# Hand-synchronised single-core kernel for LayerNorm, the 2×2 prefix-product mixer and the GELU feed-forward, across all five engines

A Trainium2 kernel in raw Bass, reviewed for correctness before it was run.

## The reference

~~~python
import numpy as np
import jax
import jax.numpy as jnp
def _softmax(x, axis=-1):
    return jax.nn.softmax(x, axis=axis)
def _gelu(x):
    return jax.nn.gelu(x, approximate=True)
def _silu(x):
    return jax.nn.silu(x)
def _sigmoid(x):
    return jax.nn.sigmoid(x)
def _layernorm(x, axis=-1, eps=1e-05):
    m = jnp.mean(x, axis=axis, keepdims=True)
    v = jnp.var(x, axis=axis, keepdims=True)
    return (x - m) / jnp.sqrt(v + eps)
def _scatter_add(tgt, idx, src, axis=0):
    return tgt.at[idx].add(src)
def _segment_sum(src, seg, n):
    return jax.ops.segment_sum(src, seg, n)
kernel_name = 'mk_prb_d1_jaxref_r8_82943a'
def setup_inputs(seed: int=0):
    np.random.seed(seed)
    _w = jnp.asarray
    def _L0_attn_setup():
        import jax, jax.numpy as jnp
        import numpy as np
        EPS_RMS = 1.1920929e-07
        def rms_norm(x):
            ms = jnp.mean(jnp.square(x), axis=-1, keepdims=True)
            return x * jax.lax.rsqrt(ms + EPS_RMS)
        def parallel_prefix_matmul(M):
            B, T = (M.shape[0], M.shape[1])
            T_pad = 1 << (T - 1).bit_length()
            if T_pad != T:
                eye = jnp.broadcast_to(jnp.eye(2, dtype=M.dtype), (B, T_pad - T, M.shape[2], 2, 2))
                M = jnp.concatenate([M, eye], axis=1)
            S = M
            stride = 1
            while stride < T_pad:
                prod = jnp.matmul(S[:, stride:], S[:, :T_pad - stride])
                S = jnp.concatenate([S[:, :stride], prod], axis=1)
                stride *= 2
            return S[:, :T]
        key = jax.random.key(seed)
        k1, k2, k3, k4 = jax.random.split(key, 4)
        B, T, D, k = (4, 256, 128, 32)
        x = jax.random.normal(k1, (B, T, D), dtype=jnp.float32)
        W_m = jax.random.normal(k2, (k * 4, D), dtype=jnp.float32) / np.sqrt(D)
        v_vec = jax.random.normal(k3, (k, 2, 1), dtype=jnp.float32) * 0.02
        W_proj = jax.random.normal(k4, (D, k * 2), dtype=jnp.float32) / np.sqrt(k * 2)
        out_scale = jnp.ones((D,), dtype=jnp.float32)
        return {'x': x, 'W_m': W_m, 'v_vec': v_vec, 'W_proj': W_proj, 'out_scale': out_scale}
    _L0_attn_in = _L0_attn_setup()
    def _L0_ffn_setup():
        import jax, jax.numpy as jnp
        import numpy as np
        N_EMBD = 128
        N_STATE = 512
        key = jax.random.key(seed)
        k_x, k_w1, k_b1, k_w2, k_b2 = jax.random.split(key, 5)
        x = jax.random.normal(k_x, (4, 256, N_EMBD), dtype=jnp.float32)
        w1 = jax.random.normal(k_w1, (N_EMBD, N_STATE), dtype=jnp.float32) * (1.0 / np.sqrt(N_EMBD))
        b1 = jax.random.normal(k_b1, (N_STATE,), dtype=jnp.float32) * 0.02
        w2 = jax.random.normal(k_w2, (N_STATE, N_EMBD), dtype=jnp.float32) * (1.0 / np.sqrt(N_STATE))
        b2 = jax.random.normal(k_b2, (N_EMBD,), dtype=jnp.float32) * 0.02
        return {'x': x, 'w1': w1, 'b1': b1, 'w2': w2, 'b2': b2}
    _L0_ffn_in = _L0_ffn_setup()
    _d = {'L0_attn_x': _L0_attn_in['x'], 'L0_attn_W_m': _L0_attn_in['W_m'], 'L0_attn_v_vec': _L0_attn_in['v_vec'], 'L0_attn_W_proj': _L0_attn_in['W_proj'], 'L0_attn_out_scale': _L0_attn_in['out_scale'], 'L0_ffn_w1': _L0_ffn_in['w1'], 'L0_ffn_b1': _L0_ffn_in['b1'], 'L0_ffn_w2': _L0_ffn_in['w2'], 'L0_ffn_b2': _L0_ffn_in['b2']}
    _x0 = _d['L0_attn_x']
    _d['L0_attn_x'] = jax.random.normal(jax.random.fold_in(jax.random.key(seed), 1), (16, 256, 128), dtype=_x0.dtype)
    del _x0
    return _d
def reference(L0_attn_x, L0_attn_W_m, L0_attn_v_vec, L0_attn_W_proj, L0_attn_out_scale, L0_ffn_w1, L0_ffn_b1, L0_ffn_w2, L0_ffn_b2):
    def _L0_attn_ref(x, W_m, v_vec, W_proj, out_scale):
        import jax, jax.numpy as jnp
        import numpy as np
        EPS_RMS = 1.1920929e-07
        def rms_norm(x):
            ms = jnp.mean(jnp.square(x), axis=-1, keepdims=True)
            return x * jax.lax.rsqrt(ms + EPS_RMS)
        def parallel_prefix_matmul(M):
            B, T = (M.shape[0], M.shape[1])
            T_pad = 1 << (T - 1).bit_length()
            if T_pad != T:
                eye = jnp.broadcast_to(jnp.eye(2, dtype=M.dtype), (B, T_pad - T, M.shape[2], 2, 2))
                M = jnp.concatenate([M, eye], axis=1)
            S = M
            stride = 1
            while stride < T_pad:
                prod = jnp.matmul(S[:, stride:], S[:, :T_pad - stride])
                S = jnp.concatenate([S[:, :stride], prod], axis=1)
                stride *= 2
            return S[:, :T]
        B, T, D = x.shape
        k = v_vec.shape[0]
        residual = x
        xn = rms_norm(x)
        M = (xn @ W_m.T).reshape(B, T, k, 2, 2)
        norms = jnp.sqrt(jnp.sum(jnp.square(M), axis=(-2, -1), keepdims=True))
        M = M / jnp.maximum(norms, 1e-06)
        S = parallel_prefix_matmul(M)
        h = jnp.matmul(S, v_vec[None, None]).squeeze(-1)
        h = h.reshape(B, T, k * 2)
        out = h @ W_proj.T
        return residual + out_scale[None, None, :] * out
    def _L0_ffn_ref(x, w1, b1, w2, b2):
        import jax, jax.numpy as jnp
        import numpy as np
        N_EMBD = 128
        N_STATE = 512
        h = jax.nn.gelu(jnp.einsum('bse,eh->bsh', x, w1) + b1, approximate=False)
        return jnp.einsum('bsh,he->bse', h, w2) + b2
    x = L0_attn_x
    xn = _layernorm(x, axis=-1)
    x = x + _L0_attn_ref(xn, L0_attn_W_m, L0_attn_v_vec, L0_attn_W_proj, L0_attn_out_scale) + _L0_ffn_ref(xn, L0_ffn_w1, L0_ffn_b1, L0_ffn_w2, L0_ffn_b2)
    return x
_drawn_inputs = setup_inputs
def setup_inputs(seed=0):
    import zlib
    import numpy as np
    out = dict(_drawn_inputs(seed))
    spreads = {'L0_attn_out_scale': (1.0, 0.6)}
    factors = {'L0_attn_W_m': 8.0,
     'L0_attn_v_vec': 8.0,
     'L0_attn_W_proj': 8.0,
     'L0_ffn_b1': 8.0,
     'L0_ffn_b2': 5.83}
    for name, (base, spread) in spreads.items():
        noise = np.random.default_rng([zlib.crc32(name.encode()), seed]).standard_normal(out[name].shape)
        drawn = base * np.exp(spread * noise) if base else spread * noise
        out[name] = jnp.asarray(drawn.astype(out[name].dtype))
    for name, factor in factors.items():
        out[name] = (out[name] * factor).astype(out[name].dtype)
    return out
~~~

## The kernel

A first version; none has passed the check yet.

The kernel computes x + attn(LN(x)) + ffn(LN(x)) on one core in raw Bass, with every cross-engine and same-engine dependency carried by a named semaphore. Tokens are processed as eight 512-column tiles. The feed-forward input matmul is a three-term float32r hi/lo split, and the mixer's 2×2 matrices are normalised directly from the unscaled projection, with the RMS factor folded into the norm floor. The prefix product is a 16-step scan over 32 segment lanes, followed by a small tree that yields each segment's starting vector. Output banks accumulate the feed-forward and the block-diagonal projection together, and the residual and bias are added on the way out.

~~~python
from contextlib import ExitStack
import concourse.bass as bass
from concourse import mybir
F32 = mybir.dt.float32
F32R = mybir.dt.float32r
ALU = mybir.AluOpType
ACT = mybir.ActivationFunctionType
LN_EPS = 1e-5
RMS_EPS = 1.1920929e-07
NORM_FLOOR = 1e-6
def block_kernel(nc, x, W_m, v_vec, W_proj, out_scale, w1, b1, w2, b2, out):
    B, T, D = x.shape
    K = v_vec.shape[0]
    NH = w1.shape[1]
    P = 128
    G = P // K
    NB = B // G
    NT = T // P
    NJ = NB * NT
    HC = NH // P
    IJ = 4
    CH = G * P
    NP = NJ // 2
    L = 16
    C = T // L
    BH = NB // 2
    S = BH * C
    CT = P // L
    assert (P, G, NJ, D) == (128, 4, 8, 128) and K * G == P and C == 16
    x_v = x.rearrange("(g b) (h p) d -> b h p g d", g=G, p=P)
    out_v = out.rearrange("(g b) (h p) d -> b h p g d", g=G, p=P)
    ctx = ExitStack()
    with ctx:
        def sb(name, shape, dt=F32):
            return ctx.enter_context(nc.sbuf_tensor(name, shape, dt))
        def sem(name):
            return ctx.enter_context(nc.semaphore(name))
        ident = sb("ident", [P, P])
        wmT = sb("wmT", [P, IJ * K])
        w1_sb = sb("w1_sb", [P, NH])
        w1_hi = sb("w1_hi", [P, NH], F32R)
        w1_lo = sb("w1_lo", [P, NH], F32R)
        w2_sb = sb("w2_sb", [P, HC, D])
        b1_sb = sb("b1_sb", [P, HC])
        b2_sb = sb("b2_sb", [P, D])
        wp_rep = sb("wp_rep", [P, 2, D])
        osc_sb = sb("osc_sb", [P, D])
        wp_bd = sb("wp_bd", [P, 2, G * D])
        v_sb = sb("v_sb", [P, 2])
        x_sb = sb("x_sb", [P, NJ, G, D])
        xn = sb("xn", [P, NJ, G, D])
        stats = sb("stats", [P, NJ, G, 6])
        mv = sb("mv", [P, NJ, G, 2])
        sd = sb("sd", [P, NJ, G])
        rstd = sb("rstd", [P, NJ, G])
        nmr = sb("nmr", [P, NJ, G])
        ms_a = sb("ms_a", [P, NJ, G])
        ms_b = sb("ms_b", [P, NJ, G])
        floor = sb("floor", [P, NJ, G])
        xT = sb("xT", [P, 4, CH])
        xT_hi = sb("xT_hi", [P, 4, CH], F32R)
        xT_lo = sb("xT_lo", [P, 4, CH], F32R)
        sq = sb("sq", [P, 2, G, IJ, K])
        sq2 = sb("sq2", [P, 2 * G, 2, K])
        nsq0 = sb("nsq0", [P, 2 * G, K])
        nsq = sb("nsq", [P, 2 * G, K])
        nrm = sb("nrm", [P, 2, G, K])
        winv = sb("winv", [P, 2, G, K])
        Mn = sb("Mn", [P, 2, IJ, G, K])
        MT = sb("MT", [P, 2, L, IJ, S])
        ST = sb("ST", [P, 2, L, 2, 2, S])
        PR = sb("PR", [P, 2, 2, 2, 2, S])
        UP = sb("UP", [P, 2, 2, 2, S // 2])
        UU = sb("UU", [P, 2, 2, S // 2])
        WP = sb("WP", [P, 2, 2, 2, S // 4])
        WW = sb("WW", [P, 2, 2, S // 4])
        HP = sb("HP", [P, 2, 2, S // 2])
        HS = sb("HS", [P, 2, 2, S])
        AP_ = sb("AP_", [P, 2, L, 2, S])
        h = sb("h", [P, 2, 2, BH, T])
        g_sb = sb("g_sb", [P, HC, NJ, CH])
        ps = [ctx.enter_context(nc.psum_tensor(f"bank{i}", [P, CH], F32)) for i in range(8)]
        T_BANK, M_BANK, F_BANK, O_BANK = (0, 1), (2, 3), (4, 5), (6, 7, 0, 1, 2, 3, 4, 5)
        x_loaded = [sem(f"x_loaded{j}") for j in range(NJ)]
        wm_loaded, w1_loaded, w2_loaded = sem("wm_loaded"), sem("w1_loaded"), sem("w2_loaded")
        b_loaded, wp_loaded, v_loaded = sem("b_loaded"), sem("wp_loaded"), sem("v_loaded")
        out_stored = sem("out_stored")
        zeroed, ident_ready = sem("zeroed"), sem("ident_ready")
        bn_done, mv_ready, sd_ready = sem("bn_done"), sem("mv_ready"), sem("sd_ready")
        rstd_ready, nmr_ready, xn_ready = sem("rstd_ready"), sem("nmr_ready"), sem("xn_ready")
        ms_step, floor_ready, resid_ready = sem("ms_step"), sem("floor_ready"), sem("resid_ready")
        resid_half = sem("resid_half")
        xT_done, xT_ready, hi_ready, lo_ready = sem("xT_done"), sem("xT_ready"), sem("hi_ready"), sem("lo_ready")
        m_done, sq_ready = sem("m_done"), sem("sq_ready")
        nsq_step, nsq_ready, nrm_ready = sem("nsq_step"), sem("nsq_ready"), sem("nrm_ready")
        winv_ready, mn_ready = sem("winv_ready"), sem("mn_ready")
        mt_done, mt_ready = sem("mt_done"), sem("mt_ready")
        prod_ready, state_ready = sem("prod_ready"), sem("state_ready")
        seg_step, h_ready = sem("seg_step"), sem("h_ready")
        f1_done, gelu_ready = sem("f1_done"), sem("gelu_ready")
        y_done, y_ready = sem("y_done"), sem("y_ready")
        w1hi_ready, w1_ready = sem("w1hi_ready"), sem("w1_ready")
        bd_zeroed, bd_ready = sem("bd_zeroed"), sem("bd_ready")
        hs_ready = sem("hs_ready")
        block = ctx.enter_context(nc.Block())
        @block.sync
        def _(sp):
            for j in range(NJ):
                sp.dma_start(x_sb[:, j], x_v[j // NT, j % NT]).then_inc(x_loaded[j], 16)
                if j == 1:
                    sp.dma_start(wmT[:, :], W_m).then_inc(wm_loaded, 16)
                    sp.dma_start(w1_sb[:, :], w1).then_inc(w1_loaded, 16)
                if j == 3:
                    sp.dma_start(b1_sb[:, :], b1).then_inc(b_loaded, 16)
            sp.dma_start(b2_sb[:, :], b2.rearrange("(a d) -> a d", a=1).broadcast_to([P, D])).then_inc(b_loaded, 16)
            sp.dma_start(w2_sb[:, :, :], w2.rearrange("(c p) e -> p c e", p=P)).then_inc(w2_loaded, 16)
            sp.dma_start(osc_sb[:, :], out_scale.rearrange("(a d) -> a d", a=1).broadcast_to([P, D])
                         ).then_inc(wp_loaded, 16)
            for g in range(G):
                sp.dma_start(wp_rep[g * K:(g + 1) * K, :, :], W_proj).then_inc(wp_loaded, 16)
                sp.dma_start(v_sb[g * K:(g + 1) * K, :], v_vec.rearrange("k i a -> k (i a)")).then_inc(v_loaded, 16)
            for j in range(NJ):
                sp.wait_ge(y_ready, j + 1)
                sp.dma_start(out_v[j // NT, j % NT], x_sb[:, j]).then_inc(out_stored, 16)
            sp.wait_ge(out_stored, 16 * NJ)
        @block.gpsimd
        def _(pool):
            nc.gpsimd.memset(ident[:, :], 0.0).then_inc(zeroed, 1)
            pool.wait_ge(zeroed, 1)
            nc.gpsimd.affine_select(out=ident[:, :], in_=ident[:, :], compare_op=ALU.not_equal, fill=1.0, base=0,
                                    pattern=[[-1, P]], channel_multiplier=1).then_inc(ident_ready, 1)
            nc.gpsimd.memset(wp_bd[:, :, :], 0.0).then_inc(bd_zeroed, 1)
            for p in range(NP):
                js = slice(2 * p, 2 * p + 2)
                pool.wait_ge(rstd_ready, p + 1)
                nc.gpsimd.tensor_tensor(ms_a[:, js], mv[:, js, :, 1], rstd[:, js], ALU.mult).then_inc(ms_step, 1)
                pool.wait_ge(ms_step, 2 * p + 1)
                nc.gpsimd.tensor_tensor(ms_b[:, js], ms_a[:, js], rstd[:, js], ALU.mult).then_inc(ms_step, 1)
                pool.wait_ge(ms_step, 2 * p + 2)
                nc.gpsimd.tensor_scalar(floor[:, js], ms_b[:, js], NORM_FLOOR * NORM_FLOOR,
                                        RMS_EPS * NORM_FLOOR * NORM_FLOOR, ALU.mult, ALU.add).then_inc(floor_ready, 1)
                for j in (2 * p, 2 * p + 1):
                    pool.wait_ge(xn_ready, j + 1)
                    nc.gpsimd.tensor_tensor(x_sb[:, j], x_sb[:, j], xn[:, j], ALU.add).then_inc(resid_half, 1)
            pool.wait_ge(bd_zeroed, 1)
            pool.wait_ge(wp_loaded, 16 * (1 + G))
            for g in range(G):
                rows = slice(g * K, (g + 1) * K)
                if g == 0:
                    pool.wait_ge(resid_half, NJ)
                else:
                    pool.wait_ge(bd_ready, g)
                nc.gpsimd.tensor_tensor(wp_bd[rows, :, g * D:(g + 1) * D], wp_rep[rows, :, :],
                                        osc_sb[rows, :].unsqueeze(1).broadcast_to([K, 2, D]),
                                        ALU.mult).then_inc(bd_ready, 1)
            pool.wait_ge(bd_ready, G)
            pool.wait_ge(b_loaded, 32)
            for j in range(NJ):
                pool.wait_ge(resid_half, j + 1)
                nc.gpsimd.tensor_tensor(x_sb[:, j], x_sb[:, j], b2_sb[:, :].unsqueeze(1).broadcast_to([P, G, D]),
                                        ALU.add).then_inc(resid_ready, 1)
        @block.scalar
        def _(act):
            def std_dev(p):
                act.wait_ge(mv_ready, p + 1)
                js = slice(2 * p, 2 * p + 2)
                nc.scalar.activation(sd[:, js], mv[:, js, :, 1], ACT.Sqrt, bias=LN_EPS).then_inc(sd_ready, 1)
            def take_xT(j):
                act.wait_ge(xT_done, j + 1)
                if j >= 4:
                    act.wait_ge(m_done, j - 3)
                nc.scalar.copy(xT[:, j % 4], ps[T_BANK[j % 2]][:, :]).then_inc(xT_ready, 1)
                if j >= 4:
                    act.wait_ge(f1_done, HC * (j - 3))
                nc.scalar.copy(xT_hi[:, j % 4], ps[T_BANK[j % 2]][:, :]).then_inc(hi_ready, 1)
            def squares(j):
                act.wait_ge(m_done, j + 1)
                if j >= 2:
                    act.wait_ge(nsq_step, 2 * (j // 2) - 1)
                nc.scalar.activation(sq[:, j % 2], ps[M_BANK[j % 2]][:, :], ACT.Square).then_inc(sq_ready, 1)
            def norms(p):
                act.wait_ge(nsq_ready, p + 1)
                if p >= 1:
                    act.wait_ge(winv_ready, p)
                nc.scalar.activation(nrm[:, :, :, :], nsq[:, :, :], ACT.Sqrt).then_inc(nrm_ready, 1)
            def take_MT(j):
                half, jj = j // 4, j % 4
                lane = (jj // NT) * C + (jj % NT) * CT
                act.wait_ge(mt_done, j + 1)
                src = ps[M_BANK[j % 2]][:, :].rearrange("p (a c l) -> p a l c", a=IJ, l=L)
                dst = MT[:, half, :, :, lane:lane + CT].rearrange("p l a c -> p a l c")
                nc.scalar.copy(dst, src).then_inc(mt_ready, 1)
            def gelus(j):
                for c in range(HC):
                    act.wait_ge(f1_done, HC * j + c + 1)
                    nc.scalar.activation(g_sb[:, c, j], ps[F_BANK[c % 2]][:, :], ACT.Gelu,
                                         bias=b1_sb[:, c:c + 1]).then_inc(gelu_ready, 1)
            std_dev(0)
            take_xT(0)
            take_xT(1)
            squares(0)
            squares(1)
            for p in range(NP):
                if p + 1 < NP:
                    std_dev(p + 1)
                norms(p)
                if p == 0:
                    act.wait_ge(b_loaded, 32)
                gelus(2 * p)
                take_MT(2 * p)
                take_MT(2 * p + 1)
                if p + 1 < NP:
                    take_xT(2 * p + 2)
                    take_xT(2 * p + 3)
                gelus(2 * p + 1)
                if p + 1 < NP:
                    squares(2 * p + 2)
                    squares(2 * p + 3)
        @block.tensor
        def _(pe):
            def transpose_x(j):
                pe.wait_ge(xn_ready, j + 1)
                if j >= 2:
                    pe.wait_ge(hi_ready, j - 1)
                    pe.wait_ge(lo_ready, j - 1)
                for g in range(G):
                    mm = nc.tensor.transpose(ps[T_BANK[j % 2]][:, g * P:(g + 1) * P], xn[:, j, g, :], ident[:, :])
                mm.then_inc(xT_done, 1)
            def matrices(j):
                pe.wait_ge(xT_ready, j + 1)
                if j == 0:
                    pe.wait_ge(wm_loaded, 16)
                if j >= 2:
                    pe.wait_ge(mt_ready, j - 1)
                for g in range(G):
                    mm = nc.tensor.matmul(ps[M_BANK[j % 2]][:, g * P:(g + 1) * P], xT[:, j % 4, g * P:(g + 1) * P],
                                          wmT[:, :], start=True, stop=True)
                mm.then_inc(m_done, 1)
            def transpose_M(j):
                pe.wait_ge(mn_ready, j + 1)
                for a in range(IJ):
                    mm = nc.tensor.transpose(ps[M_BANK[j % 2]][:, a * P:(a + 1) * P], Mn[:, j % 2, a], ident[:, :])
                mm.then_inc(mt_done, 1)
            def ffn_in(j):
                if j == 0:
                    pe.wait_ge(w1_ready, 1)
                pe.wait_ge(hi_ready, j + 1)
                for c in range(HC):
                    if HC * j + c >= 2:
                        pe.wait_ge(gelu_ready, HC * j + c - 1)
                    bank, cols = ps[F_BANK[c % 2]], slice(c * P, (c + 1) * P)
                    nc.tensor.matmul(bank[:, :], w1_hi[:, cols], xT_hi[:, j % 4], start=True, stop=False)
                    nc.tensor.matmul(bank[:, :], w1_lo[:, cols], xT_hi[:, j % 4], start=False, stop=False)
                    if c == 0:
                        pe.wait_ge(lo_ready, j + 1)
                    nc.tensor.matmul(bank[:, :], w1_hi[:, cols], xT_lo[:, j % 4], start=False,
                                     stop=True).then_inc(f1_done, 1)
            def ffn_out(j):
                bank = ps[O_BANK[j]]
                if j == 0:
                    pe.wait_ge(w2_loaded, 16)
                pe.wait_ge(gelu_ready, HC * (j + 1) if j < 6 else HC * NJ)
                if j in (2, 3):
                    pe.wait_ge(lo_ready, NJ)
                    pe.wait_ge(hi_ready, NJ)
                if j in (4, 5):
                    pe.wait_ge(mt_ready, NJ)
                for g in range(G):
                    for c in range(HC):
                        nc.tensor.matmul(bank[:, g * D:(g + 1) * D], g_sb[:, c, j, g * P:(g + 1) * P], w2_sb[:, c],
                                         start=(g == 0 and c == 0), stop=False, skip_group_check=True)
            def project(j):
                half, jj = j // 4, j % 4
                pe.wait_ge(h_ready, half + 1)
                if j == 0:
                    pe.wait_ge(bd_ready, G)
                bank, tok = ps[O_BANK[j]], slice((jj % NT) * P, (jj % NT + 1) * P)
                for i in range(2):
                    mm = nc.tensor.matmul(bank[:, :], h[:, half, i, jj // NT, tok], wp_bd[:, i],
                                          start=False, stop=(i == 1), skip_group_check=True)
                mm.then_inc(y_done, 1)
            pe.wait_ge(ident_ready, 1)
            transpose_x(0)
            transpose_x(1)
            matrices(0)
            matrices(1)
            for p in range(NP):
                ffn_in(2 * p)
                transpose_M(2 * p)
                transpose_M(2 * p + 1)
                if p + 1 < NP:
                    transpose_x(2 * p + 2)
                    transpose_x(2 * p + 3)
                ffn_in(2 * p + 1)
                if p + 1 < NP:
                    matrices(2 * p + 2)
                    matrices(2 * p + 3)
                if p == 2:
                    ffn_out(0)
            for j in range(1, 4):
                ffn_out(j)
            for j in range(4):
                project(j)
            for j in range(4, NJ):
                ffn_out(j)
            for j in range(4, NJ):
                project(j)
        @block.vector
        def _(dve):
            steps = {"seg": 0, "prod": 0, "state": 0}
            def moments(p):
                for j in (2 * p, 2 * p + 1):
                    dve.wait_ge(x_loaded[j], 16)
                    for g in range(G):
                        nc.vector.bn_stats(stats[:, j, g], x_sb[:, j, g]).then_inc(bn_done, 1)
                for j in (2 * p, 2 * p + 1):
                    for g in range(G):
                        dve.wait_ge(bn_done, G * j + g + 1)
                        last = nc.vector.bn_aggr(mv[:, j, g], stats[:, j, g])
                last.then_inc(mv_ready, 1)
            def layernorm(p):
                js = slice(2 * p, 2 * p + 2)
                dve.wait_ge(sd_ready, p + 1)
                nc.vector.reciprocal(rstd[:, js], sd[:, js]).then_inc(rstd_ready, 1)
                dve.wait_ge(rstd_ready, p + 1)
                nc.vector.scalar_tensor_tensor(nmr[:, js], mv[:, js, :, 0], -1.0, rstd[:, js],
                                               ALU.mult, ALU.mult).then_inc(nmr_ready, 1)
                dve.wait_ge(nmr_ready, p + 1)
                for j in (2 * p, 2 * p + 1):
                    for g in range(G):
                        last = nc.vector.tensor_scalar(xn[:, j, g], x_sb[:, j, g], rstd[:, j, g:g + 1],
                                                       nmr[:, j, g:g + 1], ALU.mult, ALU.add)
                    last.then_inc(xn_ready, 1)
            def low_part(j):
                dve.wait_ge(hi_ready, j + 1)
                if j >= 4:
                    dve.wait_ge(f1_done, HC * (j - 3))
                nc.vector.tensor_tensor(xT_lo[:, j % 4], ps[T_BANK[j % 2]][:, :],
                                        xT_hi[:, j % 4].bitcast(F32), ALU.subtract).then_inc(lo_ready, 1)
            def squared_norms(p):
                s4 = sq[:, :, :, :, :].rearrange("p j g a k -> p (j g) a k")
                dve.wait_ge(sq_ready, 2 * p + 2)
                nc.vector.tensor_tensor(sq2[:, :, :, :], s4[:, :, 0:2], s4[:, :, 2:4], ALU.add).then_inc(nsq_step, 1)
                dve.wait_ge(nsq_step, 2 * p + 1)
                nc.vector.tensor_tensor(nsq0[:, :, :], sq2[:, :, 0], sq2[:, :, 1], ALU.add).then_inc(nsq_step, 1)
                dve.wait_ge(nsq_step, 2 * p + 2)
                dve.wait_ge(floor_ready, p + 1)
                if p >= 1:
                    dve.wait_ge(nrm_ready, p)
                fl = floor[:, 2 * p:2 * p + 2].rearrange("p j g -> p (j g)").unsqueeze(2).broadcast_to([P, 2 * G, K])
                nc.vector.tensor_tensor(nsq[:, :, :], nsq0[:, :, :], fl, ALU.max).then_inc(nsq_ready, 1)
            def normalise(p):
                dve.wait_ge(nrm_ready, p + 1)
                nc.vector.reciprocal(winv[:, :, :, :], nrm[:, :, :, :]).then_inc(winv_ready, 1)
                dve.wait_ge(winv_ready, p + 1)
                for j in (2 * p, 2 * p + 1):
                    if j >= 2:
                        dve.wait_ge(mt_done, j - 1)
                    src = ps[M_BANK[j % 2]][:, :].rearrange("p (g a k) -> p a g k", g=G, a=IJ)
                    w = winv[:, j % 2].unsqueeze(1).broadcast_to([P, IJ, G, K])
                    nc.vector.tensor_tensor(Mn[:, j % 2], src, w, ALU.mult).then_inc(mn_ready, 1)
            def multiply(out4, a, b, lanes):
                return nc.vector.tensor_tensor(out4, a.unsqueeze(2).broadcast_to([P, 2, 2, 2 * lanes]),
                                               b.unsqueeze(1).broadcast_to([P, 2, 2, 2 * lanes]), ALU.mult)
            def scan_step(half, l):
                if l == 0:
                    dve.wait_ge(mt_ready, 4 * (half + 1))
                    steps["state"] += 1
                    nc.vector.tensor_copy(ST[:, half, 0], MT[:, half, 0].rearrange("p (i c) s -> p c i s", i=2)
                                          ).then_inc(state_ready, 1)
                    return
                pr = PR[:, l % 2]
                dve.wait_ge(state_ready, steps["state"])
                multiply(pr.rearrange("p i c k s -> p i c (k s)"),
                         MT[:, half, l].rearrange("p (i k) s -> p i (k s)", i=2),
                         ST[:, half, l - 1].rearrange("p c k s -> p c (k s)"), S).then_inc(prod_ready, 1)
                steps["prod"] += 1
                dve.wait_ge(prod_ready, steps["prod"])
                nc.vector.tensor_tensor(ST[:, half, l].rearrange("p c i s -> p i c s"), pr[:, :, :, 0],
                                        pr[:, :, :, 1], ALU.add).then_inc(state_ready, 1)
                steps["state"] += 1
            def seg(ins):
                ins.then_inc(seg_step, 1)
                steps["seg"] += 1
                return steps["seg"]
            def compose(dst, tmp, later, earlier, n):
                for k in range(2):
                    done = seg(nc.vector.tensor_tensor(
                        tmp[:, k], later[:, k].unsqueeze(1).broadcast_to([P, 2, 2, n]),
                        earlier[:, :, k].unsqueeze(2).broadcast_to([P, 2, 2, n]), ALU.mult))
                dve.wait_ge(seg_step, done)
                done = seg(nc.vector.tensor_tensor(dst, tmp[:, 0], tmp[:, 1], ALU.add))
                dve.wait_ge(seg_step, done)
            def carry(dst, mat, vec, n):
                tmp = HP[:, :, :, 0:n]
                done = seg(nc.vector.tensor_tensor(tmp, mat, vec.unsqueeze(2).broadcast_to([P, 2, 2, n]), ALU.mult))
                dve.wait_ge(seg_step, done)
                done = seg(nc.vector.tensor_tensor(dst, tmp[:, 0], tmp[:, 1], ALU.add))
                dve.wait_ge(seg_step, done)
            def segment_starts(half):
                tot = ST[:, half, L - 1]
                hs = HS[:, half]
                dve.wait_ge(state_ready, steps["state"])
                compose(UU[:, :, :, :], UP, tot[:, :, :, 1::2], tot[:, :, :, 0::2], S // 2)
                compose(WW[:, :, :, :], WP, UU[:, :, :, 1::2], UU[:, :, :, 0::2], S // 4)
                for q in range(3):
                    carry(hs[:, :, 4 * q + 4::C], WW[:, :, :, q::C // 4], hs[:, :, 4 * q::C], BH)
                carry(hs[:, :, 2::4], UU[:, :, :, 0::2], hs[:, :, 0::4], S // 4)
                carry(hs[:, :, 1::2], tot[:, :, :, 0::2], hs[:, :, 0::2], S // 2)
            def apply_starts(half):
                hs = HS[:, half]
                for c in range(2):
                    done = seg(nc.vector.tensor_tensor(
                        AP_[:, c], ST[:, half, :, c],
                        hs[:, c].unsqueeze(1).unsqueeze(1).broadcast_to([P, L, 2, S]), ALU.mult))
                dve.wait_ge(seg_step, done)
                dst = h[:, half].rearrange("p i b (c l) -> p l i (b c)", l=L)
                nc.vector.tensor_tensor(dst, AP_[:, 0], AP_[:, 1], ALU.add).then_inc(h_ready, 1)
            def output(j):
                dve.wait_ge(y_done, j + 1)
                dve.wait_ge(resid_ready, j + 1)
                nc.vector.tensor_tensor(x_sb[:, j].rearrange("p g d -> p (g d)"), ps[O_BANK[j]][:, :],
                                        x_sb[:, j].rearrange("p g d -> p (g d)"), ALU.add).then_inc(y_ready, 1)
            moments(0)
            layernorm(0)
            dve.wait_ge(w1_loaded, 16)
            nc.vector.tensor_copy(w1_hi[:, :], w1_sb[:, :]).then_inc(w1hi_ready, 1)
            moments(1)
            dve.wait_ge(w1hi_ready, 1)
            nc.vector.tensor_tensor(w1_lo[:, :], w1_sb[:, :], w1_hi[:, :].bitcast(F32),
                                    ALU.subtract).then_inc(w1_ready, 1)
            low_part(0)
            low_part(1)
            for p in range(NP):
                squared_norms(p)
                if p + 1 < NP:
                    layernorm(p + 1)
                normalise(p)
                if p == 0:
                    dve.wait_ge(v_loaded, 16 * G)
                    for half in range(2):
                        last = nc.vector.tensor_copy(HS[:, half, :, 0::C],
                                                     v_sb[:, :].unsqueeze(2).broadcast_to([P, 2, BH]))
                    last.then_inc(hs_ready, 1)
                    dve.wait_ge(hs_ready, 1)
                if p + 2 < NP:
                    moments(p + 2)
                if p == 2:
                    for l in range(0, 8):
                        scan_step(0, l)
                if p + 1 < NP:
                    low_part(2 * p + 2)
                    low_part(2 * p + 3)
            for l in range(8, L):
                scan_step(0, l)
            segment_starts(0)
            apply_starts(0)
            for l in range(L):
                scan_step(1, l)
                if l in (6, 9, 12, 15):
                    output((l - 6) // 3)
            segment_starts(1)
            apply_starts(1)
            for j in range(4, NJ):
                output(j)
_INS = ['L0_attn_x', 'L0_attn_W_m', 'L0_attn_v_vec', 'L0_attn_W_proj', 'L0_attn_out_scale',
        'L0_ffn_w1', 'L0_ffn_b1', 'L0_ffn_w2', 'L0_ffn_b2']
_OUTS = [((16, 256, 128), 'float32')]
def kernel(**inputs):
    import numpy as _np
    import concourse.bacc as _bacc
    from concourse import mybir as _mybir
    from concourse.bass_utils import run_bass_kernel_spmd as _run
    nc = _bacc.Bacc("TRN2", target_bir_lowering=False, num_devices=1)
    laid = dict(inputs)
    laid['L0_attn_W_m'] = _np.asarray(inputs['L0_attn_W_m']).reshape(32, 4, 128).transpose(2, 1, 0).reshape(128, 128)
    laid['L0_attn_W_proj'] = _np.asarray(inputs['L0_attn_W_proj']).reshape(128, 32, 2).transpose(1, 2, 0)
    laid['L0_ffn_b1'] = _np.asarray(inputs['L0_ffn_b1']).reshape(4, 128).T
    arrays, args = {}, []
    for name in _INS:
        a = _np.ascontiguousarray(laid[name])
        arrays[f"in_{name}_dram"] = a
        args.append(nc.dram_tensor(f"in_{name}_dram", a.shape, _mybir.dt.from_np(a.dtype), kind="ExternalInput").ap())
    for i, (shape, dtype) in enumerate(_OUTS):
        dt = _mybir.dt.from_np(_np.dtype(dtype))
        args.append(nc.dram_tensor(f"out_{i}_dram", shape, dt, kind="ExternalOutput").ap())
    block_kernel(nc, *args)
    r = _run(nc, [arrays], core_ids=[0])
    got = tuple(r.results[0][f"out_{i}_dram"] for i in range(len(_OUTS)))
    return got[0]
~~~

## The check

The check is the build for the chip, then a run in the instruction-level simulator with its race detector on. The run must end, and the outputs must be finite and agree with the reference within bounds. The ways it can end:

A. it passes
B. a data race: two accesses to the same memory (SBUF, PSUM or DRAM) that nothing orders, a PSUM bank conflict among them
C. a semaphore race: a wait that different increments can meet, or an increment or clear that is not ordered with a wait and can change what the wait sees
D. deadlock or hang: instructions wait on each other for ever, whether the build finds the cycle, the simulator stops, or the run times out
E. NaN or inf turns up in an output or on the way
F. wrong values: finite, but they differ from the reference by more than the check allows
G. a read of memory that was never written or still holds another tile's data, or an access out of bounds
H. the build refuses the kernel: no space, an operand or instruction that the hardware rules do not allow, or a check of the builder such as low-precision accumulation
I. the chip stops the program with an error

## The review, before the run

**PSUM, all eight banks in use.**
- T banks 0/1: `transpose_x(j)` waits `hi_ready` and `lo_ready` at j-1, so both ACT copies and the DVE subtraction of tile j-2 are done. `low_part` starts after `hi_ready`, so ACT and DVE never share the bank.
- M banks 2/3: `matrices(j)` waits `mt_ready` j-1. `transpose_M(j)` waits `mn_ready` j+1, which follows squares, norms and the DVE read.
- F banks 4/5: tile-chunk n waits `gelu_ready` n-1, so the GELU of chunk n-2 has finished.
- Reuse as output banks: j=2,3 wait `lo_ready`/`hi_ready` 8, j=4,5 wait `mt_ready` 8, j=6,7 wait `gelu_ready` 32. Safe.

**Open accumulation.** `start=(g == 0 and c == 0)` fires once per output bank. The Trainium skill's "PSUM — Partial Sum Buffer" page says that clears the written-bits of the whole bank over the quadrants written, here all four. Groups g=1..3 therefore overwrite on their first write, then accumulate. `project` adds over all 512 columns.

**SBUF slots.**
- `xT[j%4]` is guarded by `m_done` j-3; `xT_hi` and `xT_lo` by `f1_done` 4(j-3), exactly `ffn_in(j-4)`.
- `sq` is guarded by `nsq_step` 2p-1, `nsq` by `nrm_ready` p, `nrm` by `winv_ready` p, and `Mn` by `mt_done` j-1.
- `x_sb[:, j]` is read by DVE, then `xn_ready`, Pool add, `resid_half`, Pool bias add, `resid_ready`, DVE `output`, `y_ready`, store. Every link has a wait.

**Same-engine dependencies.** `bn_done` reaches G*j+g+1 before each aggregate. `rstd_ready`, `nmr_ready`, `w1hi_ready`, `nsq_step`, `winv_ready`, `hs_ready`, `prod_ready`, `state_ready` and `seg_step` cover the DVE chains. `AP_` reuse in half 1 is ordered through `h_ready`, `project`, `y_done` and `output(0)`.

**Semaphores.** Each compute semaphore has one producer engine. Shared DMA semaphores are waited only at their totals: `b_loaded` 32, `wp_loaded` 80, `v_loaded` 64, `out_stored` 128.

**Deadlock.** Walking p=0..3, each wait points to work queued earlier on its producer. For example, `std_dev(3)` needs `mv_ready` 4 from `moments(3)` in DVE trip 1. `take_xT(7)` needs `f1_done` 16 from `ffn_in(3)` in PE trip 1. DVE's `output(0..3)` needs `h_ready` 1, Pool's `bd_ready` and `resid_ready`, and PE work already released.

**Algebra and layout.**
- The floor is 1e-12·(var·rstd² + RMS_EPS), which equals the reference clamp after cancelling the RMS factor.
- Lane b·16 + h·8 + c with t = 16c + l matches the `h` rearrange.
- `ST` is stored column-first, and both `compose` and `carry` multiply later by earlier.
- `HS` lanes are covered by 0::16, then 4, 8, 12, then 2::4, then 1::2.
- `wp_bd` is zeroed before its diagonal blocks are written.

**Numerics.** The float32r split drops only lo·lo. Long products of unit-norm matrices underflow toward zero in the reference too, and no infinity arises. The GELU is the exact form.

**Space.** SBUF totals about 207,512 bytes per partition. The Trainium skill's "SBUF — State Buffer" page gives about 208 KiB (212,992) usable, so it fits with roughly 5 KB spare.

**Least trust: operand forms the builder may refuse.**
- `bias=LN_EPS` passes a float to ACTIVATE. The Trainium skill's "ScalarE: Activation LUTs" page allows immediate bias, but the builder must accept an arbitrary value.
- `nrm[:, :, :, :]` is written from the three-dimensional `nsq[:, :, :]`, and `sq[:, j % 2]` from a flat bank; element counts and order agree, ranks do not.
- `Mn[:, j % 2, a]` enters the transpose as [128, 4, 32].
- Stepped slices such as `4 * q + 4::C` must round their counts up.
- `tensor_tensor` operands never exceed three free dimensions. Each float32r operand is written by an instruction with that output type.

No race, count error or uninitialised read survived the trace; what remains is builder acceptance.

A 0.61, B 0.05, C 0.02, D 0.02, E 0.03, F 0.07, G 0.02, H 0.17, I 0.01

Forecast: A.

## The result

The version passed the check.

## Why

The run shows only that the whole version passes. No try with a part left out is shown, so every slip below is worked from the code and not run.

**Open accumulation in the output banks.** `ffn_out` sets `start=(g == 0 and c == 0)`, one clear per bank.
- By the PSUM rule the review cites, that clear covers the whole bank over all four quadrants. Groups g=1..3 then overwrite on their first matmul and add on the next three.
- After `ffn_out` every column's bit is set, so both matmuls of `project`, with `start=False`, add.
- With `start=(c == 0)`, the clear at g=3 would leave bits set only on the last 128 columns. `project` would then overwrite the feed-forward sums in columns 0..383, giving finite wrong values.

**Banks that change roles.** `O_BANK` reuses all six working banks.
- Banks 0/1 wait for `lo_ready` and `hi_ready` at NJ, the last reads of transposed x in PSUM.
- Banks 2/3 wait for `mt_ready` at NJ.
- Banks 4/5 wait for `gelu_ready` at 32, through `HC * (j + 1) if j < 6 else HC * NJ`.
- For j=6 the plain form would ask for 28. By then `ffn_in(7)` has already made the PE wait for 30, so the last two GELUs, one on bank 4 and one on bank 5, could still be pending; the one on bank 4 would race with `ffn_out(6)`.

**Slots of the split.** `xT_hi[:, j % 4]` and `xT_lo[:, j % 4]` are rewritten after `f1_done, HC * (j - 3)`. At j=4 that is 4, all four chunks of `ffn_in(0)`. In this order the count is already met on ACT, since `gelus(2)`, queued before `take_xT(4)`, waits for 12, and DVE follows through `hi_ready`.

**One T bank, three readers.** ACT copies `xT`, then `xT_hi`. DVE's `low_part` waits `hi_ready, j + 1`, so the two engines never read the bank together. `transpose_x(j)` waits for both `hi_ready` and `lo_ready` at j-1, which covers tile j-2. `xT_ready` alone counts neither the copy to `xT_hi` nor the subtraction.

**Scan and starts.**
- `PR[:, l % 2]` is reused two steps later. `dve.wait_ge(state_ready, steps["state"])` before each product means the sum of step l-1, and so that of l-2, is finished.
- `segment_starts` fills lanes 4, 8, 12, then `2::4`, then `1::2`, each from lanes already written. Reversing the last two `carry` calls would read unwritten lanes.
- Lane b·16 + h·8 + c in `take_MT` agrees with `(b c)` in the rearrange of `h`, because the stride of b is 256 = 16·16.

**Normalisation without RMS.** With r the RMS factor, M/max(n·r, 1e-6) becomes raw/max(n, 1e-6/r). `floor` holds 1e-12·(ms + RMS_EPS), the square of 1e-6/r. Apart from rounding, each factor has norm at most 1, so no prefix product grows much beyond it and the scan does not overflow.

**In-place residual.** `x_sb[:, j]` passes through `xn_ready`, `resid_half`, `resid_ready`, `y_ready` and then the store, each waited on.

**Builder forms.** The build took the float bias `LN_EPS`, the operands of unequal rank, the three-dimensional transpose input and the stepped slices. The SBUF total of 207,512 bytes fitted.

The evidence does not settle how close the values came to the bounds, or whether the three-term split was needed. How many other waits are implied by earlier ones is also open.

## On a chip

ScalarE's `Sqrt` and `Gelu` come from activation tables with error budgets of their own, by the skill page on ScalarE that the review cites. How the chip's float32r rounding treats the hi/lo split, and how long the kernel takes, rest on nothing shown.

## The review in hindsight

The forecast was right. The step it rested on was the count of each reuse guard against the tile it must cover: `hi_ready`/`lo_ready` at j-1 for tile j-2, `f1_done` at 4(j-3) for `ffn_in(j-4)`, and the final totals before the output banks take over. The single `start` per bank was read correctly, with the reason the later groups and `project` add.

The SBUF sum of 207,512 bytes is exact when the tiles are added again.

The review left its largest doubt, 0.17, on operand forms such as `bias=LN_EPS` and `nrm[:, :, :, :]` from `nsq[:, :, :]`. The pages say an immediate bias exists but not what the builder accepts, so that doubt could not be closed by reading. The build accepted all of them.

One thin place is the deadlock paragraph, which gives three examples and a claim for the rest. The walk holds for `ffn_out(2)` (`low_part(7)` is queued in DVE trip 2) and for the scan that starts in trip 2 (`take_MT(3)` is queued in ACT trip 1), but these are not written out.

## What to carry to other kernels

When several matmul groups share a PSUM bank and a later pass adds onto all of them, count how many `start` flags fire in that bank: one clear covers the whole bank over the quadrants written. When banks or slots change roles, check that each wait reaches the count of the last reader, especially where the regular formula gives less than the total. For a hand-synchronised kernel, write each guard as "count n means tile m is finished" and compare m with the tile being overwritten.
